# A change to a kernel

A Trainium2 kernel in raw Bass. Each change is traced through the code before it is run; then its result is given, and at the end why.

## The inputs

From the reference program:

~~~python
kernel_name = 'mk_decoder_postln_d1_seqx_r4_3af257'
~~~

The reference program's inputs, by name, type and shape:

~~~text
x: float32 [8, 256, 512]
ctx_2048: float32 [8, 256, 512]
L0_attn_cond: float32 [2, 128, 512]
L0_attn_Wq: float32 [512, 512]
L0_attn_bq: float32 [512]
L0_attn_Wkv: float32 [512, 1024]
L0_attn_bkv: float32 [1024]
L0_attn_Wp: float32 [512, 512]
L0_attn_bp: float32 [512]
L0_xattn_ln_w: float32 [512]
L0_xattn_ln_b: float32 [512]
L0_xattn_wq: float32 [2048, 512]
L0_xattn_wq_scale: float32 []
L0_xattn_q_in_scale: float32 [512]
L0_xattn_wqx: float32 [2048, 512]
L0_xattn_wqx_scale: float32 []
L0_xattn_qx_in_scale: float32 [512]
L0_xattn_wk: float32 [1024, 512]
L0_xattn_wk_scale: float32 []
L0_xattn_k_in_scale: float32 [512]
L0_xattn_wv: float32 [1024, 512]
L0_xattn_wv_scale: float32 []
L0_xattn_v_in_scale: float32 [512]
L0_xattn_w_kv_x: float32 [2048, 512]
L0_xattn_qln_w: float32 [128]
L0_xattn_qln_b: float32 [128]
L0_xattn_kln_w: float32 [128]
L0_xattn_kln_b: float32 [128]
L0_xattn_qxln_w: float32 [128]
L0_xattn_qxln_b: float32 [128]
L0_xattn_kxln_w: float32 [128]
L0_xattn_kxln_b: float32 [128]
L0_xattn_wproj: float32 [512, 4096]
L0_xattn_proj_w_scale: float32 []
L0_xattn_proj_in_scale: float32 []
L0_xattn_proj_smooth: float32 [4096]
L0_ffn_ln1_w: float32 [512]
L0_ffn_ln2_w: float32 [512]
L0_ffn_Wq: float32 [512, 512]
L0_ffn_Wk: float32 [512, 512]
L0_ffn_Wv: float32 [512, 512]
L0_ffn_Wo: float32 [512, 512]
L0_ffn_A: float32 [512, 16]
L0_ffn_B: float32 [16, 2048]
L0_ffn_W_in_base: float32 [2048, 512]
L0_ffn_W_up_base: float32 [2048, 512]
L0_ffn_W_down: float32 [512, 2048]
~~~

## The kernel

This version passes the check below. Parts that the changes do not touch are left out, as marked.

~~~python
from contextlib import ExitStack
import concourse.bass as bass
from concourse import mybir
F32 = mybir.dt.float32
F32R = mybir.dt.float32r
BF16 = mybir.dt.bfloat16
U16 = mybir.dt.uint16
ALU = mybir.AluOpType
ACT = mybir.ActivationFunctionType
AX = mybir.AxisListType
P = 128
D = 512
KB = D // P
TOK = 2048
TILES = TOK // P
NB, SEQ = 8, 256
KEYS = 256
HEADS1, HD1 = 16, 32
GROUPS, HPG, HD2 = 8, 2, 128
CATB = 2 * GROUPS * HPG
# ... lines 21 to 24 left out
def wait(eng, sem, value):
    if isinstance(value, int) and value <= 0:
        return
    eng.wait_ge(sem, value)
class Line:
    def __init__(self, eng, sem, per=0):
        self.eng, self.sem, self.per, self.base, self.k = eng, sem, per, 0, 0
    def at(self, n):
        assert self.k in (0, self.per), (self.k, self.per)
        self.base, self.k = n * self.per, 0
    def __call__(self, ins):
        ins.then_inc(self.sem, 1)
        self.k += 1
    def settle(self):
        self.eng.wait_ge(self.sem, self.base + self.k)
    def end(self):
        assert self.k == self.per, (self.k, self.per)
def f32(ap):
    return ap.bitcast(F32)
# ... lines 44 to 63 left out
def kv_stage(nc, m, kT, v_int, wp_hi, wp_lo, wq_hi, wq_lo, A):
    with ExitStack() as ctx:
# ... lines 66 to 144 left out
        def _(dve):
            line = Line(dve, dve_line)
# ... lines 147 to 149 left out
            line(nc.vector.tensor_tensor(wq_lo[:, :, :], wq[:, :, :], f32(wq_hi[:, :, :]), ALU.subtract))
# ... lines 151 to 165 left out
            line(nc.vector.tensor_scalar(kh, kh, MAGIC, MAGIC, ALU.add, ALU.subtract))
# ... lines 167 to 171 left out
            for a in range(3):
# ... lines 173 to 176 left out
                if a < 2:
                    for j in range(2):
                        kj = k_f[:, j, :].rearrange("p (h d) -> p h d", d=HD1)
                        line(nc.vector.tensor_tensor(kj, kj, k_part[:, j, :, a, :], ALU.subtract))
# ... lines 181 to 197 left out
            line(nc.vector.tensor_scalar(v_f[:, :, :], v_f[:, :, :], MAGIC, 127.0, ALU.subtract, ALU.min))
# ... lines 199 to 203 left out
            for f in range(KB):
                line(nc.vector.scalar_tensor_tensor(wp_lo[:, f, :], wp[:, f, :], v_fs[:, f:f + 1],
                                                    f32(wp_hi[:, f, :]), ALU.mult, ALU.subtract))
            line.settle()
def stage1(nc, A, x_sum):
    HG = HEADS1 // 2
    SCALE = 1.0 / HD1 ** 0.5
    with ExitStack() as outer:
# ... lines 212 to 244 left out
        pT_ps = [m.ps(f"pT_ps{i}", [P, 2, 2, 2 * P], BF16) for i in range(2)]
# ... lines 246 to 252 left out
        pT_done, pT_ready, pv_done = m.sem("pT_done"), m.sem("pT_ready"), m.sem("pv_done")
        o_ready, oT_done, oT_hi_ready, oT_ready = m.sem("o_ready"), m.sem("oT_done"), m.sem("oT_hi_ready"), m.sem("oT_ready")
        out_proj, y_ready, y_out = m.sem("out_proj"), m.sem("y_ready"), m.sem("y_out")
        head_line, tail_line, pool_line = m.sem("head_line"), m.sem("tail_line"), m.sem("pool_line")
        pool_go = m.sem("pool_go")
        block = ctx.enter_context(nc.Block())
        def tiles(eng, body):
            body(0)
            with eng.Fori(1, TILES - 1) as t:
                body(t)
            body(TILES - 1)
        @block.sync
        def _(sp):
# ... lines 266 to 268 left out
            def body(t):
                wait(sp, xT_split, t)
                sp.dma_start(xT[:, :, :], xT_d[:, :, bass.ds(t * P, P)]).then_inc(xT_in, 16)
                if not (isinstance(t, int) and t == 0):
                    sp.wait_ge(y_ready, t)
                    sp.dma_start(x_sum[bass.ds(t * P - P, P), :], y[:, :]).then_inc(y_out, 16)
                sp.dma_start(xrow[:, :], A["x"][bass.ds(t * P, P), :]).then_inc(row_in, 16)
            tiles(sp, body)
# ... lines 277 to 280 left out
        def _(pool):
            identity(nc, pool, ident[:, :], ident_ready, 0)
            identity(nc, pool, ident_f[:, :], ident_ready, 2)
            def body(t):
                pool.wait_ge(xT_in, 16 * t + 16)
                wait(pool, q_proj, t)
                pool.sem_inc(pool_go, 1)
                nc.gpsimd.tensor_scalar(xT_hi[:, :, :], xT[:, :, :], 1.0, None, ALU.mult).then_inc(pool_line, 1)
                pool.wait_ge(pool_line, t + 1)
                nc.gpsimd.tensor_tensor(xT_lo[:, :, :], xT[:, :, :], f32(xT_hi[:, :, :]), ALU.subtract
                                        ).then_inc(xT_split, 1)
            tiles(pool, body)
        @block.tensor
        def _(pe):
            def project(t):
                pe.wait_ge(xT_split, t + 1)
                wait(pe, y_ready, t - 1 if isinstance(t, int) else t - 1)
                for k in range(KB):
                    for n, (a, b) in enumerate(((xT_hi, wq_hi), (xT_hi, wq_lo), (xT_lo, wq_hi))):
                        last = nc.tensor.matmul(qp_ps[:, :], a[:, k, :], b[:, k, :], start=(k == 0 and n == 0),
                                                stop=(k == KB - 1 and n == 2))
                last.then_inc(q_proj, 1)
# ... lines 303 to 318 left out
            def transpose_p(t, g):
                pe.wait_ge(rounded, t * HG + g + 1)
                wait(pe, pT_ready, t * HG + g - 1)
                for i in range(2):
                    for kt in range(2):
                        last = nc.tensor.transpose(pT_ps[g % 2][:, i, kt, 0:P], p_q[:, g % 2, i, kt * P:(kt + 1) * P],
                                                   ident[:, :])
                last.then_inc(pT_done, 1)
            def weigh(t, g):
                pe.wait_ge(pT_ready, t * HG + g + 1)
                if g == 0:
                    wait(pe, o_ready, t)
                for i in range(2):
                    h = 2 * g + i
                    for kt in range(2):
                        last = nc.tensor.matmul(o_ps[:, h * HD1:(h + 1) * HD1], pT[:, g % 2, i, kt, :],
                                                v_int[:, kt, h * HD1:(h + 1) * HD1], start=(kt == 0), stop=(kt == 1))
                last.then_inc(pv_done, 1)
            def body(t):
                last_tile = isinstance(t, int) and t == TILES - 1
                score(t, 0)
                score(t, 1)
                for g in range(HG):
                    transpose_p(t, g)
                    if g:
                        weigh(t, g - 1)
                    if g + 2 < HG:
                        score(t, g + 2)
                    if g == 3 and not last_tile:
                        project(t + 1)
                    if g == 6 and not last_tile:
                        transpose_q(t + 1)
                weigh(t, HG - 1)
                pe.wait_ge(o_ready, t + 1)
                if not last_tile:
                    pe.wait_ge(qT_ready, t + 2)
                for k in range(KB):
                    last = nc.tensor.transpose(oT_ps[:, k * P:(k + 1) * P], o_f[:, k * P:(k + 1) * P], ident_f[:, :])
                last.then_inc(oT_done, 1)
                pe.wait_ge(oT_ready, t + 1)
                if not last_tile:
                    pe.wait_ge(q_read, t + 2)
                for k in range(KB):
                    for n, (a, b) in enumerate(((oT_hi, wp_hi), (oT_hi, wp_lo), (oT_lo, wp_hi))):
                        last = nc.tensor.matmul(qp_ps[:, :], a[:, k, :], b[:, k, :], start=(k == 0 and n == 0),
                                                stop=(k == KB - 1 and n == 2))
                last.then_inc(out_proj, 1)
            pe.wait_ge(ident_ready, 4)
            project(0)
            transpose_q(0)
            tiles(pe, body)
        @block.scalar
        def _(act):
# ... lines 372 to 375 left out
            def copy_p(t, g):
                act.wait_ge(pT_done, t * HG + g + 1)
                wait(act, pv_done, t * HG + g - 1)
                nc.scalar.copy(pT[:, g % 2, :, :, :].rearrange("p i k c -> p (i k) c"),
                               pT_ps[g % 2][:, :, :, 0:P].rearrange("p i k c -> p (i k) c")).then_inc(pT_ready, 1)
            def body(t):
                last_tile = isinstance(t, int) and t == TILES - 1
                par = t % 2
                for g in range(HG):
                    act.wait_ge(nmax_ready, t * HG + g + 1)
                    wait(act, rounded, t * HG + g - 1)
                    for i in range(2):
                        h = 2 * g + i
                        last = nc.scalar.activation(e_f[:, g % 2, i, :], s_ps[g % 2][:, i, :], ACT.Exp,
                                                    bias=nmax[:, h:h + 1], scale=q_s[:, par, h:h + 1]
                                                    if isinstance(par, int) else q_s[:, bass.ds(par, 1), h],
                                                    accum_out=den[:, h:h + 1])
                    last.then_inc(exped, 1)
                    if g:
                        copy_p(t, g - 1)
                copy_p(t, HG - 1)
                if not last_tile:
                    copy_q(t + 1)
                act.wait_ge(oT_done, t + 1)
                wait(act, out_proj, t)
                nc.scalar.copy(oT_hi[:, :, :].rearrange("p k c -> p (k c)"), oT_ps).then_inc(oT_hi_ready, 1)
            copy_q(0)
            tiles(act, body)
        @block.vector
        def _(dve):
            head = Line(dve, head_line, 8)
            tail = Line(dve, tail_line, 3 * HG + 1)
            def quantise_q(t):
                head.at(t)
                q3 = q_f[:, :].rearrange("p (h d) -> p h d", d=HD1)
                par = t % 2
                qs = q_s[:, par, :] if isinstance(par, int) else q_s[:, bass.ds(par, 1), :].rearrange("p a h -> p (a h)")
# ... lines 413 to 415 left out
                head(nc.vector.tensor_reduce(q_am[:, :], q3, axis=AX.X, op=ALU.max, apply_absolute_value=True))
                head.settle()
                head(nc.vector.tensor_scalar(q_t[:, :], q_am[:, :], SCALE / 127.0, 1e-8, ALU.mult, ALU.max))
                head.settle()
                head(nc.vector.tensor_scalar(qs, q_t[:, :], 1.0, None, ALU.mult))
                head(nc.vector.reciprocal(q_r[:, :], q_t[:, :]))
                head.settle()
                head(nc.vector.tensor_scalar(q_r[:, :], q_r[:, :], SCALE, None, ALU.mult))
                head.settle()
                head(nc.vector.tensor_tensor(q3, q3, q_r[:, :].unsqueeze(2).to_broadcast([P, HEADS1, HD1]), ALU.mult))
                head.settle()
                head(nc.vector.tensor_scalar(q_f[:, :], q_f[:, :], MAGIC, MAGIC, ALU.add, ALU.subtract))
                head.settle()
                head(nc.vector.tensor_scalar(q_rep[:, :, 0, :], q3, 127.0, -127.0, ALU.min, ALU.max))
                head.settle()
                nc.vector.tensor_copy(q_rep[:, :, 1:3, :],
                                      q_rep[:, :, 0:1, :].to_broadcast([P, HEADS1, 2, HD1])).then_inc(q_int, 1)
            def maximum(t, g):
                par = t % 2
                qs = (q_s[:, par, 2 * g:2 * g + 2] if isinstance(par, int)
# ... lines 436 to 442 left out
            def body(t):
                last_tile = isinstance(t, int) and t == TILES - 1
                tail.at(t)
                maximum(t, 0)
                for g in range(HG):
# ... lines 448 to 453 left out
                    nc.vector.tensor_scalar(p_q[:, g % 2, :, :], e_m[:, :, :], MAGIC, 255.0, ALU.subtract, ALU.min
# ... lines 455 to 466 left out
                nc.vector.tensor_tensor(oT_lo[:, :, :].rearrange("p k c -> p (k c)"), oT_ps,
                                        f32(oT_hi[:, :, :]).rearrange("p k c -> p (k c)"), ALU.subtract
# ... lines 469 to 477 left out
            tiles(dve, body)
def norm_stage(nc, stage, src, dst):
    G, EPS = 4, 1e-5
    N = TILES // G
    with ExitStack() as ctx:
# ... lines 483 to 521 left out
        def _(dve):
            for n in range(N):
# ... lines 524 to 534 left out
                for j in range(G):
                    i = n * G + j
                    last = nc.vector.tensor_scalar(y[n % 2][:, j, :], x[n % 2][:, j, :], mv[:, i, 0:1],
                                                   rstd[:, i:i + 1], ALU.subtract, ALU.mult)
# ... lines 539 to 545 left out
def prepare(nc, stage, x_d, cols_d, kinds, xq, ctx_d, c_hi, c_lo):
    EPS, J = 1e-5, TG // P
    K = len(kinds)
    with ExitStack() as ctx:
# ... lines 550 to 569 left out
        craw = m.sb("craw", [P, KB, TG]) if c_hi is not None else None
        @block.sync
        def _(sp):
            sp.dma_start(cols[:, :, :], cols_d).then_inc(consts, 16)
            for n in range(NTG):
# ... lines 575 to 577 left out
                if c_hi is not None:
# ... lines 579 to 584 left out
        def _(pool):
# ... lines 586 to 588 left out
            for n in range(NTG):
# ... lines 590 to 593 left out
                if c_hi is not None:
# ... lines 595 to 598 left out
                    nc.gpsimd.tensor_tensor(c_lo[:, :, s], craw[:, :, :], f32(c_hi[:, :, s]), ALU.subtract
# ... lines 600 to 624 left out
        def _(dve):
            line = Line(dve, line_sem)
            dve.wait_ge(consts, 16)
            line(nc.vector.reciprocal(rsc[:, :, :], cols[:, 2:6, :]))
            for n in range(NTG):
# ... lines 630 to 640 left out
                for j in range(J):
                    last = nc.vector.tensor_scalar(x[:, j, :], x[:, j, :], mv[:, j, 0:1], rstd[:, j:j + 1],
                                                   ALU.subtract, ALU.mult)
                last.then_inc(normed, 1)
                for k in range(KB):
                    u = n * KB + k
                    dve.wait_ge(lnT_ready, u + 1)
                    for i, kind in enumerate(kinds):
# ... lines 649 to 661 left out
                        last = nc.vector.tensor_tensor(xq[i][:, k, n * TG:(n + 1) * TG], t[:, :], c[:, :], ALU.subtract)
# ... lines 663 to 666 left out
def attend(nc, stage, A, w_d, sc_d, lncols_d, rsmooth_d, blk0, xq, c_hi, c_lo, cat_d):
    cross = c_hi is not None
    QW, KV = HPG * HD2, HD2
    WC = QW + 2 * KV
    J = SEQ // P
# ... lines 672 to 674 left out
    units = GROUPS * NB
    with ExitStack() as ctx:
# ... lines 677 to 682 left out
        rsm, rsmr = m.sb("rsm", [P, GROUPS * HPG]), m.sb("rsmr", [P, GROUPS * HPG])
# ... lines 684 to 694 left out
        pT_hi, pT_lo = m.sb("pT_hi", [P, 2, 4, P], F32R), m.sb("pT_lo", [P, 2, 4, P], F32R)
# ... lines 696 to 698 left out
        cat = m.sb("cat", [P, HPG, SEQ], BF16)
        pp_ps = m.ps("pp_ps", [P, J, WC])
        t_ps = m.ps("t_ps", [P, HPG * SEQ])
        s_ps = m.ps("s_ps", [P, 4, KEYS])
        pT_ps = m.ps("pT_ps", [P, 2, 4, P])
        o_ps = m.ps("o_ps", [P, HPG, SEQ])
        names = ("consts w_in w_split ident_ready projected v_hi_ready mv_ready rstd_ready normed qkT_done qkf_ready "
                 "qk_hi_ready qk_split scored nmax_ready exped rden_ready p_ready pT_done pT_hi_ready pT_ready weighed clipped "
                 "cat_ready cat_out w_hi_ready head_line tail_line y_sum scales_ready dve_go max_ready")
        S = {n: m.sem(n) for n in names.split()}
        (consts, w_in, w_split, ident_ready, projected, v_hi_ready, mv_ready, rstd_ready, normed, qkT_done, qkf_ready,
         qk_hi_ready, qk_split, scored, nmax_ready, exped, rden_ready, p_ready, pT_done, pT_hi_ready, pT_ready, weighed, clipped,
         cat_ready, cat_out, w_hi_ready, head_line, tail_line, y_sum, scales_ready, dve_go, max_ready) = S.values()
        block = ctx.enter_context(nc.Block())
# ... lines 713 to 727 stand in the diff
                    part[:, bass.ds(par, 1), k, c0:c1].rearrange("p a c -> p (a c)"))
        def ahead(g, b, n, by):
            if isinstance(n, int) and not 0 <= n + by < units:
                return None
            b += by
            return (g + b // NB if b // NB else g), b % NB, n + by
        @block.sync
        def _(sp):
            w_v = w_d.rearrange("g (k p) n -> g p k n", p=P)
            def load_w(g):
                wait(sp, w_split, KB * g)
                if isinstance(g, int):
                    sp.dma_start(w_raw[:, :, :], w_v[g]).then_inc(w_in, 16)
                else:
                    sp.dma_start(w_raw[:, :, :], w_v[bass.ds(g, 1)].rearrange("a p k n -> p (a k) n")).then_inc(w_in, 16)
            sp.dma_start(wsc[:, :, :], sc_d).then_inc(consts, 16)
            sp.dma_start(lnc[:, :], lncols_d).then_inc(consts, 16)
# ... lines 745 to 771 stand in the diff
                            last = nc.tensor.matmul(pp_ps[:, j, QW:WC], c[:, k, tok], weights(w, g, k, QW, WC),
                                                    start=(k == 0 and y == 0), stop=(k == KB - 1 and y == 2))
                last.then_inc(projected, 1)
            def transpose_qk(g, b, n, kind):
                if kind == 0:
                    pe.wait_ge(normed, J * n + J)
                    wait(pe, qkf_ready, 2 * n)
                else:
                    pe.wait_ge(qkf_ready, 2 * n + 1)
                blocks = range(4) if kind == 0 else range(4, 6)
                for i in blocks:
                    c = (i - blocks[0]) * P
                    last = nc.tensor.transpose(t_ps[:, c:c + P], qk_n[:, i, :], ident[:, :])
                last.then_inc(qkT_done, 1)
# ... lines 786 to 794 left out
            def transpose_p(n):
                pe.wait_ge(p_ready, n + 1)
                wait(pe, pT_ready, n)
                for kt in range(2):
                    for i in range(4):
                        last = nc.tensor.transpose(pT_ps[:, kt, i, :], p_n[:, i, kt * P:(kt + 1) * P], ident[:, :])
                    last.then_inc(pT_done, 1)
            def weigh(g, b, n):
                pe.wait_ge(pT_ready, n + 1)
                wait(pe, clipped, n)
                for kt in range(2):
                    for a, (v, p) in enumerate(((v_hi, pT_hi), (v_hi, pT_lo), (v_lo, pT_hi))):
                        last = nc.tensor.matmul(o_ps[:, :, :].rearrange("p h t -> p (h t)"), v[:, b % NV, kt, :],
                                                p[:, kt, :, :].rearrange("p i c -> p (i c)"),
                                                start=(kt == 0 and a == 0), stop=(kt == 1 and a == 2))
                last.then_inc(weighed, 1)
# ... lines 811 to 826 stand in the diff
                project(0, 0, 0, j)
            for kind in range(2):
                transpose_qk(0, 0, 0, kind)
            for j in range(J):
                project(0, 1, 1, j)
            rotate(pe, body)
            weigh(GROUPS - 1, NB - 1, units - 1)
        @block.scalar
        def _(act):
            def values(g, b, n, j):
                act.wait_ge(projected, J * n + j + 1)
                nc.scalar.copy(v_hi[:, b % NV, j, :], pp_ps[:, j, QW + KV:WC]).then_inc(v_hi_ready, 1)
            def affine(g, b, n, kind):
                cols = QKC[kind]
                act.wait_ge(qkT_done, 2 * n + kind + 1)
                wait(act, qk_split, 2 * n - 1 + kind)
                nc.scalar.activation(qk_f[:, cols], t_ps[:, 0:cols.stop - cols.start], ACT.Identity,
                                     bias=lnc[:, 2 * kind + 1:2 * kind + 2], scale=lnc[:, 2 * kind:2 * kind + 1]
                                     ).then_inc(qkf_ready, 1)
                act.wait_ge(qkf_ready, 2 * n + kind + 1)
                wait(act, scored, n)
                nc.scalar.copy(qk_hi[:, cols], qk_f[:, cols]).then_inc(qk_hi_ready, 1)
            def normalise_p(n, heads):
                for i in heads:
                    last = nc.scalar.mul(p_n[:, i, :], e_f[:, i, :], rden[:, i:i + 1])
                return last
            def weights_hi(g, k):
                if k == 0:
                    act.wait_ge(w_in, 16 * g + 16)
                for i, c0, c1 in KINDS:
                    last = nc.scalar.mul(weights(w_hi, g, k, c0, c1), w_raw[:, k, c0:c1], wsum[:, i, k:k + 1])
                if cross:
# ... lines 859 to 888 stand in the diff
                weights_hi(0, k)
            for j in range(J):
                values(0, 0, 0, j)
            for kind in range(2):
                affine(0, 0, 0, kind)
            for j in range(J):
                values(0, 1, 1, j)
            rotate(act, body)
        @block.gpsimd
        def _(pool):
            identity(nc, pool, ident[:, :], ident_ready, 0)
            nc.gpsimd.memset(half[:, :], -0.5).then_inc(ident_ready, 1)
            pool.wait_ge(ident_ready, 3)
            def inverse_deviation(g, b, n, j):
                pool.wait_ge(mv_ready, J * n + j + 1)
                nc.gpsimd.tensor_tensor(rstd[:, j, :], ve[:, j, :], half[:, :], ALU.pow).then_inc(rstd_ready, 1)
            def split(g, b, n, kind):
                cols = QKC[kind]
                pool.wait_ge(qk_hi_ready, 2 * n + kind + 1)
                nc.gpsimd.tensor_tensor(qk_lo[:, cols], qk_f[:, cols], f32(qk_hi[:, cols]), ALU.subtract).then_inc(qk_split, 1)
            def add_power(g, b, n):
                pool.wait_ge(clipped, n + 1)
                nc.gpsimd.tensor_tensor(yt[:, :, :], yb[:, :, :], rc[:, :, :], ALU.add).then_inc(y_sum, 1)
            def round_output(g, b, n):
                pool.wait_ge(y_sum, n + 1)
# ... lines 914 to 944 stand in the diff
                dve.sem_inc(dve_go, 1)
                for i, c0, c1 in KINDS:
                    last = nc.vector.scalar_tensor_tensor(weights(w_lo, g, k, c0, c1), w_raw[:, k, c0:c1],
                                                          wsum[:, i, k:k + 1], f32(weights(w_hi, g, k, c0, c1)),
                                                          ALU.mult, ALU.subtract)
                if cross:
                    last = nc.vector.tensor_tensor(weights(w_lo, g, k, QW, WC), w_raw[:, k, QW:WC],
                                                   f32(weights(w_hi, g, k, QW, WC)), ALU.subtract)
                last.then_inc(w_split, 1)
# ... lines 954 to 961 stand in the diff
                head(last)
                head.settle()
                dve.sem_inc(dve_go, 1)
                for i in range(3):
                    last = nc.vector.bn_aggr(mv[:, j, i, :], st[:, j, i, :])
                head(last)
                head.settle()
                nc.vector.tensor_scalar(ve[:, j, :], mv[:, j, :, 1], EPS, None, ALU.add).then_inc(mv_ready, 1)
                nc.vector.tensor_tensor(v_lo[:, b % NV, j, :], pp_ps[:, j, QW + KV:WC], f32(v_hi[:, b % NV, j, :]),
                                        ALU.subtract)
            def normalise(g, b, n, j):
                dve.wait_ge(rstd_ready, J * n + j + 1)
                wait(dve, qkT_done, 2 * n)
                for i in range(3):
# ... lines 976 to 987 stand in the diff
                wait(dve, cat_ready, n)
                for h in range(HPG):
                    r = (rsm[:, g * HPG + h:g * HPG + h + 1] if isinstance(g, int) else
                         rsm[:, bass.ds(g * HPG + h, 1)])
                    last = nc.vector.tensor_scalar(yc[:, h, :], o_ps[:, h, :], r, FP8_MAX, ALU.mult, ALU.min)
                tail(last)
                tail.settle()
                tail(nc.vector.tensor_scalar(yb[:, :, :], yc[:, :, :], -FP8_MAX, None, ALU.max))
                tail.settle()
                tail(nc.vector.tensor_scalar(rc[:, :, :].bitcast(U16), yb[:, :, :].bitcast(U16), 0x7F80, None,
                                             ALU.bitwise_and))
                tail.settle()
# ... lines 1000 to 1025 stand in the diff
            nc.vector.reciprocal(rsm[:, :], rsmr[:, :]).then_inc(scales_ready, 1)
            dve.wait_ge(scales_ready, 1)
            for k in range(KB):
                weights_lo(0, k)
            moments(0, 0, 0, 0)
            normalise(0, 0, 0, 0)
            moments(0, 0, 0, 1)
# ... lines 1033 to 1041 stand in the diff
        m = Mem(nc, ctx, "s2")
        xq = [m.sb(f"xq{i}", [P, KB, TOK], F32R) for i in range(3)]
        prepare(nc, "ps", x1, A["ln_cols"], [0, 1, 2], xq, None, None, None)
        attend(nc, "as", A, A["w_self"], A["sc_self"], A["lnc_self"], A["smooth"][0], 0, xq, None, None, cat_d)
        prepare(nc, "px", x1, A["ln_cols"], [3], xq[:1], A["ctxT"], xq[1], xq[2])
        attend(nc, "ax", A, A["w_cross"], A["sc_cross"], A["lnc_cross"], A["smooth"][1], CATB // 2, xq, xq[1], xq[2],
               cat_d)
def stage3(nc, A, x1, cat_d, x_sum):
    WB = 2
    with ExitStack() as ctx:
        m = Mem(nc, ctx, "s3")
        w_hi, w_lo = m.sb("w_hi", [P, CATB, D], F32R), m.sb("w_lo", [P, CATB, D], F32R)
        raw = [m.sb(f"raw{i}", [P, WB, D]) for i in range(2)]
        cb = [m.sb(f"cb{i}", [P, CATB, P], BF16) for i in range(2)]
        cr = [m.sb(f"cr{i}", [P, CATB, P], F32R) for i in range(2)]
# ... lines 1057 to 1109 left out
        def _(dve):
            dve.wait_ge(consts, 16)
            nc.vector.tensor_tensor(scale[:, :], sc[:, 0:1], sc[:, 1:2], ALU.mult).then_inc(scale_ready, 1)
            for i in range(NW):
# ... lines 1114 to 1117 left out
                nc.vector.tensor_tensor(w_lo[:, s, :], raw[i % 2][:, :, :], f32(w_hi[:, s, :]), ALU.subtract
# ... lines 1119 to 1127 left out
def modulation_weights(nc, A, m, qk_w, vm_w, a_w):
    with ExitStack() as ctx:
# ... lines 1130 to 1164 left out
        def _(dve):
            line = Line(dve, line_sem)
# ... lines 1167 to 1180 left out
            for (hi, lo), src in ((qk_w, raw), (vm_w, vm_f), (a_w, a_f)):
                line(nc.vector.tensor_tensor(lo[:, :, :], src[:, :, :], f32(hi[:, :, :]), ALU.subtract))
            line.settle()
def stage4(nc, A, x2, xnT_d, modh_d):
    J, NBLK = SEQ // P, KB
    SCALE, EPS = 1.0 / HD1 ** 0.5, 1e-6
    with ExitStack() as outer:
# ... lines 1188 to 1211 left out
        pT_ps = m.ps("pT_ps", [P, 2, 4, P])
        ha_ps, mod_ps = m_ps[0:RANK, 0:SEQ], m_ps[0:RANK, SEQ:2 * SEQ]
        names = ("ident_ready mask_ready x_in0 x_in1 sq_line ve_ready rstd_ready normed xT_out0 xT_out1 "
                 "fill_done fill_hi fill_split ha_done scored masked copied line_a nmax_ready exped rden_ready "
                 "p01_ready p23_ready pT_done pT_hi pT_ready weighed tanh_ready modh_ready modh_out")
        (ident_ready, mask_ready, x_in0, x_in1, sq_line, ve_ready, rstd_ready, normed, xT_out0, xT_out1,
         fill_done, fill_hi, fill_split, ha_done, scored, masked, copied, line_a, nmax_ready, exped, rden_ready,
         p01_ready, p23_ready, pT_done, pT_hi, pT_ready, weighed, tanh_ready, modh_ready, modh_out) = (
            m.sem(n) for n in names.split())
# ... lines 1221 to 1224 left out
        UNITS = 4 * NB
# ... lines 1226 to 1237 left out
        def _(sp):
# ... lines 1239 to 1250 left out
            for b in range(NB):
                if b + 2 < NB:
                    load(b + 2)
                if b + 1 < NB:
# ... lines 1255 to 1257 left out
            for i in range(2):
                sp.wait_ge(xT_out[i], 16 * NB)
            sp.wait_ge(modh_out, 16 * NB)
        @block.gpsimd
        def _(pool):
# ... lines 1263 to 1267 left out
            def normalise(u):
                pool.wait_ge(rden_ready, u + 1)
                if u:
                    pool.wait_ge(pT_done, 2 * u)
                for h in (2, 3):
                    nc.gpsimd.tensor_scalar(p_n[:, h, 0, :], e_f[:, h, 0, :], rden[:, h, 0:1], None, ALU.mult)
                    last = nc.gpsimd.tensor_scalar(p_n[:, h, 1:3, :], e_f[:, h, 1:3, :], rden[:, h, 1:2], None, ALU.mult)
                last.then_inc(p23_ready, 1)
# ... lines 1276 to 1285 left out
            normalise(0)
            for u in range(UNITS):
                b, g = u // 4, u % 4
                if u + 1 < UNITS:
                    normalise(u + 1)
                if g == 2 and b + 2 < NB:
                    power(b + 2)
        @block.tensor
        def _(pe):
# ... lines 1295 to 1328 left out
            def score(u):
# ... lines 1330 to 1334 left out
                for blk, (j, kt) in enumerate(((0, 0), (1, 0), (1, 1))):
                    for n, (z, w) in enumerate(parts):
                        for h in range(4):
                            r = slice(h * HD1, (h + 1) * HD1)
                            last = nc.tensor.matmul(s_ps[:, h, blk, :], qkT[b % 2][z][r, g, j * P:(j + 1) * P],
                                                    qkT[b % 2][w][r, KB + g, kt * P:(kt + 1) * P], start=(n == 0), stop=(n == 2))
                last.then_inc(scored, 1)
            def transpose_p(u, i):
                pe.wait_ge((p01_ready, p23_ready)[i], u + 1)
                if u or i:
                    pe.wait_ge(pT_ready, 2 * u + i)
                for h in range(2):
                    for blk in range(3):
                        last = nc.tensor.transpose(pT_ps[:, h, blk, :], p_n[:, 2 * i + h, blk, :], ident[:, :])
                last.then_inc(pT_done, 1)
            def weigh(u):
# ... lines 1351 to 1353 left out
                pe.wait_ge(pT_ready, 2 * u + 2)
# ... lines 1355 to 1368 left out
            for u in range(UNITS):
                b, g = u // 4, u % 4
                slots = SLOTS[g] if b + 1 < NB else (None, None)
# ... lines 1372 to 1375 left out
                if slots[0] is not None:
# ... lines 1377 to 1380 left out
                if slots[1] is not None:
                    fill(b + 1, slots[1])
        @block.scalar
        def _(act):
# ... lines 1385 to 1406 left out
            def copy_p(u, i):
# ... lines 1408 to 1410 left out
                nc.scalar.copy(pT[0][:, HALF[i], :, :], pT_ps[:, :, 0:3, :]).then_inc(pT_hi, 1)
# ... lines 1412 to 1422 left out
            for u in range(UNITS):
                b, g = u // 4, u % 4
                slots = SLOTS[g] if b + 1 < NB else (None, None)
# ... lines 1426 to 1435 left out
                for s in slots:
                    if s is not None:
                        keep_high(b + 1, s)
            tanh(NB - 1)
        @block.vector
        def _(dve):
            line = Line(dve, line_a)
# ... lines 1443 to 1456 left out
            def keep_low(b, s):
# ... lines 1458 to 1461 left out
                nc.vector.tensor_tensor(lo, f_ps[:, :], f32(hi), ALU.subtract).then_inc(fill_split, 1)
# ... lines 1463 to 1477 left out
            def normalise(u):
                dve.wait_ge(exped, 2 * u + 2)
                if u:
                    dve.wait_ge(p23_ready, u)
                    dve.wait_ge(pT_done, 2 * u - 1)
                nc.vector.reciprocal(rden[:, :, :], den[:, :, :]).then_inc(rden_ready, 1)
                dve.wait_ge(rden_ready, u + 1)
                for h in (0, 1):
                    nc.vector.tensor_scalar(p_n[:, h, 0, :], e_f[:, h, 0, :], rden[:, h, 0:1], None, ALU.mult)
                    last = nc.vector.tensor_scalar(p_n[:, h, 1:3, :], e_f[:, h, 1:3, :], rden[:, h, 1:2], None, ALU.mult)
                last.then_inc(p01_ready, 1)
            def split_p(u, i):
                dve.wait_ge(pT_hi, 2 * u + i + 1)
                nc.vector.tensor_tensor(pT[1][:, HALF[i], :, :].rearrange("p h a c -> p h (a c)"),
                                        pT_ps[:, :, 0:3, :].rearrange("p h a c -> p h (a c)"),
                                        f32(pT[0][:, HALF[i], :, :]).rearrange("p h a c -> p h (a c)"),
                                        ALU.subtract).then_inc(pT_ready, 1)
# ... lines 1495 to 1510 left out
            normalise(0)
            add_mask(1)
            maxima(1)
            for u in range(UNITS):
                b, g = u // 4, u % 4
                slots = SLOTS[g] if b + 1 < NB else (None, None)
                if g == 0 and b:
                    modulate(b - 1)
                split_p(u, 0)
                if u + 2 < UNITS:
                    add_mask(u + 2)
                split_p(u, 1)
                if u + 2 < UNITS:
                    maxima(u + 2)
                if slots[0] is not None:
                    keep_low(b + 1, slots[0])
                if u + 1 < UNITS:
                    normalise(u + 1)
                if slots[1] is not None:
                    keep_low(b + 1, slots[1])
                if b + 2 < NB:
# ... lines 1532 to 1535 left out
            modulate(NB - 1)
def stage5(nc, A, x2, xnT_d, modh_d, x_sum):
# ... lines 1538 to 1541 left out
    with ExitStack() as ctx:
# ... lines 1543 to 1597 left out
        def _(pool):
            for n in range(N):
# ... lines 1600 to 1604 left out
                nc.gpsimd.tensor_tensor(mr[1][:, :], mh[:, :], f32(mr[0][:, :]), ALU.subtract).then_inc(mr_ready, 1)
                for f in range(FB):
                    u = n * FB + f
                    pool.wait_ge(a_hi, u + 1)
                    nc.gpsimd.tensor_tensor(a_r[1][:, f, :], a_f[u % 2][:, :], f32(a_r[0][:, f, :]), ALU.subtract
# ... lines 1610 to 1664 left out
        def _(dve):
            def split_w(c):
# ... lines 1667 to 1674 left out
                for i in range(2):
                    for k in range(KB):
                        nc.vector.scalar_tensor_tensor(w[i][1][:, k, :], raw[i][:, k, :], ln[:, 1, k:k + 1],
                                                       f32(w[i][0][:, k, :]), ALU.mult, ALU.subtract)
                nc.vector.tensor_tensor(w[2][1][:, :, :], raw[2][:, :, :], f32(w[2][0][:, :, :]), ALU.subtract
# ... lines 1680 to 1695 left out
            nc.vector.tensor_tensor(b_w[1][:, :], b_raw[:, :], f32(b_w[0][:, :]), ALU.subtract).then_inc(b_ready, 1)
# ... lines 1697 to 1725 left out
def kernel(**inputs):
# ... lines 1727 to 1742 left out
    arrays |= {
# ... lines 1744 to 1748 left out
        "smooth": c(xa("proj_smooth").reshape(2, GROUPS * HPG, P).transpose(0, 2, 1)),
    }
    by_group = lambda a: a.reshape(GROUPS, -1, D).transpose(0, 2, 1)
    kvx = xa("w_kv_x")
    arrays["w_self"] = c(np.concatenate([by_group(xa("wq")), by_group(xa("wk")), by_group(xa("wv"))], 2))
    arrays["w_cross"] = c(np.concatenate([by_group(xa("wqx")), by_group(kvx[:GROUPS * P]), by_group(kvx[GROUPS * P:])], 2))
    def scales(names):
        last = np.stack([np.broadcast_to(xa(n + "_scale"), (P,)) for n in names] + [np.broadcast_to(xa(names[0] + "_scale"), (P,))], 1)
# ... lines 1757 to 1773 left out
~~~

## The check

Each version is built for the chip and then run in the instruction-level simulator with its race detector on. The run must end, and the outputs must be finite and agree with the reference within bounds. A version can fail by a data race, a semaphore race, a deadlock, NaN or inf, wrong values, a read of memory that it has not written, or a refusal by the build. The simulator fills memory that was never written with NaN and refuses most reads of bytes that still belong to an earlier tile.

## Change 1, to the kernel above

~~~diff
--- before.py
+++ after.py
@@ -713,15 +713,18 @@
         QKC = (slice(0, HPG * SEQ), slice(HPG * SEQ, QK))
         KINDS = ((0, 0, QW),) if cross else ((0, 0, QW), (1, QW, QW + KV), (2, QW + KV, WC))
         def rotate(eng, body):
-            body(0, 0, 0)
+            peel = 3
+            for b in range(peel):
+                body(0, b, b)
             with eng.Fori(0, GROUPS - 1) as g:
-                for b in range(1, NB):
+                for b in range(peel, NB):
                     body(g, b, g * NB + b)
-                body(g + 1, 0, g * NB + NB)
-            for b in range(1, NB):
+                for b in range(peel):
+                    body(g + 1, b, g * NB + (NB + b))
+            for b in range(peel, NB):
                 body(GROUPS - 1, b, (GROUPS - 1) * NB + b)
         def next_weights(g, b):
-            return b - 2 if 2 <= b < 2 + KB and not (isinstance(g, int) and g == GROUPS - 1) else None
+            return () if isinstance(g, int) and g == GROUPS - 1 else {3: (0,), 4: (1, 2), 5: (3,)}.get(b, ())
         def weights(part, g, k, c0, c1):
             par = g % 2
             return (part[:, par, k, c0:c1] if isinstance(par, int) else
@@ -745,27 +748,33 @@
             sp.dma_start(rsmr[:, :], rsmooth_d).then_inc(consts, 16)
             load_w(0)
             def body(g, b, n):
-                if b == 1 and not (isinstance(g, int) and g == GROUPS - 1):
+                if b == 0 and not isinstance(g, int):
                     load_w(g + 1)
                 sp.wait_ge(cat_ready, n + 1)
                 blk = blk0 + g * HPG
                 dst = (cat_d[blk:blk + HPG, :, b * SEQ:(b + 1) * SEQ] if isinstance(g, int) else
                        cat_d[bass.ds(blk, HPG), :, b * SEQ:(b + 1) * SEQ])
                 sp.dma_start(dst.rearrange("h p t -> p h t"), cat[:, :, :]).then_inc(cat_out, 16)
-            rotate(sp, body)
+            with sp.Fori(0, GROUPS - 1) as g:
+                for b in range(NB):
+                    body(g, b, g * NB + b)
+            for b in range(NB):
+                body(GROUPS - 1, b, (GROUPS - 1) * NB + b)
             sp.wait_ge(cat_out, 16 * units)
         @block.tensor
         def _(pe):
-            def project(g, b, n, j):
+            def project(g, b, n, j, share=None):
                 if b == 0 and j == 0:
                     pe.wait_ge(w_split, KB * g + KB)
                 wait(pe, normed, J * n - J + j + 1)
                 tok = slice(b * SEQ + j * P, b * SEQ + (j + 1) * P)
-                for i, c0, c1 in KINDS:
+                for i, c0, c1 in {0: KINDS[:1], 1: KINDS[1:], None: KINDS}[share]:
                     for k in range(KB):
                         for y, w in enumerate((w_hi, w_lo)):
                             last = nc.tensor.matmul(pp_ps[:, j, c0:c1], xq[i][:, k, tok], weights(w, g, k, c0, c1),
                                                     start=(k == 0 and y == 0), stop=(k == KB - 1 and y == 1))
+                if share == 0:
+                    return
                 if cross:
                     for k in range(KB):
                         for y, (c, w) in enumerate(((c_hi, w_hi), (c_hi, w_lo), (c_lo, w_hi))):
@@ -811,16 +820,18 @@
             def body(g, b, n):
                 before, after, second = (ahead(g, b, n, by) for by in (-1, 1, 2))
                 score(n)
+                if second:
+                    project(*second, 0)
                 if before:
                     weigh(*before)
                 if after:
                     transpose_qk(*after, 0)
                 if second:
-                    project(*second, 0)
+                    project(*second, 1, 0)
                 if after:
                     transpose_qk(*after, 1)
                 if second:
-                    project(*second, 1)
+                    project(*second, 1, 1)
                 transpose_p(n)
             pe.wait_ge(ident_ready, 3)
             for j in range(J):
@@ -859,30 +870,30 @@
                     last = nc.scalar.copy(weights(w_hi, g, k, QW, WC), w_raw[:, k, QW:WC])
                 last.then_inc(w_hi_ready, 1)
             def body(g, b, n):
-                after, second, k = ahead(g, b, n, 1), ahead(g, b, n, 2), next_weights(g, b)
+                after, second, ks = ahead(g, b, n, 1), ahead(g, b, n, 2), next_weights(g, b)
                 act.wait_ge(nmax_ready, n + 1)
                 for i in range(4):
                     last = nc.scalar.activation(e_f[:, i, :], s_ps[:, i, :], ACT.Exp, bias=nmax[:, i:i + 1], scale=SCALE,
                                                 accum_out=den[:, i:i + 1])
                 last.then_inc(exped, 1)
-                if after:
-                    affine(*after, 0)
+                if second:
+                    values(*second, 0)
                 act.wait_ge(rden_ready, n + 1)
                 wait(act, pT_done, 2 * n)
                 normalise_p(n, (0, 1))
-                if second:
-                    values(*second, 0)
+                if after:
+                    affine(*after, 0)
+                normalise_p(n, (2, 3)).then_inc(p_ready, 1)
                 if after:
                     affine(*after, 1)
-                normalise_p(n, (2, 3)).then_inc(p_ready, 1)
-                if k is not None:
-                    weights_hi(g + 1, k)
                 if second:
                     values(*second, 1)
                 wait(act, weighed, n)
                 for kt in range(2):
                     act.wait_ge(pT_done, 2 * n + kt + 1)
                     nc.scalar.copy(pT_hi[:, kt, :, :], pT_ps[:, kt, :, :]).then_inc(pT_hi_ready, 1)
+                for k in ks:
+                    weights_hi(g + 1, k)
             act.wait_ge(consts, 48)
             act.wait_ge(scales_ready, 1)
             for k in range(KB):
@@ -914,31 +925,29 @@
                 wait(pool, cat_out, 16 * n)
                 nc.gpsimd.tensor_tensor(cat[:, :, :], yt[:, :, :], rc[:, :, :], ALU.subtract).then_inc(cat_ready, 1)
             def body(g, b, n):
-                before, after, second = (ahead(g, b, n, by) for by in (-1, 1, 2))
-                if before:
-                    add_power(*before)
+                earlier, after, second = (ahead(g, b, n, by) for by in (-2, 1, 2))
                 if after:
-                    split(*after, 0)
+                    inverse_deviation(*after, 1)
+                if earlier:
+                    add_power(*earlier)
+                    round_output(*earlier)
                 if second:
                     inverse_deviation(*second, 0)
                 if after:
+                    split(*after, 0)
                     split(*after, 1)
-                if second:
-                    inverse_deviation(*second, 1)
-                if before:
-                    round_output(*before)
             for j in range(J):
                 inverse_deviation(0, 0, 0, j)
             for kind in range(2):
                 split(0, 0, 0, kind)
-            for j in range(J):
-                inverse_deviation(0, 1, 1, j)
+            inverse_deviation(0, 1, 1, 0)
             rotate(pool, body)
-            add_power(GROUPS - 1, NB - 1, units - 1)
-            round_output(GROUPS - 1, NB - 1, units - 1)
+            for b in (NB - 2, NB - 1):
+                add_power(GROUPS - 1, b, units - NB + b)
+                round_output(GROUPS - 1, b, units - NB + b)
         @block.vector
         def _(dve):
-            head = Line(dve, head_line, 4)
+            head = Line(dve, head_line, 2)
             tail = Line(dve, tail_line, 3)
             def weights_lo(g, k):
                 dve.wait_ge(w_hi_ready, KB * g + k + 1)
@@ -954,8 +963,7 @@
             def segment(i, j):
                 return pp_ps[:, j, i * HD2:(i + 1) * HD2]
             def moments(g, b, n, j):
-                if j == 0:
-                    head.at(n)
+                head.at(J * n + j)
                 dve.wait_ge(v_hi_ready, J * n + j + 1)
                 for i in range(3):
                     last = nc.vector.bn_stats(st[:, j, i, :], segment(i, j))
@@ -976,12 +984,12 @@
                     last = nc.vector.tensor_scalar(qk_n[:, J * i + j, :], segment(i, j), mv[:, j, i, 0:1],
                                                    rstd[:, j, i:i + 1], ALU.subtract, ALU.mult)
                 last.then_inc(normed, 1)
-            def split_p(g, b, n):
-                for kt in range(2):
-                    dve.wait_ge(pT_hi_ready, 2 * n + kt + 1)
-                    last = nc.vector.tensor_tensor(pT_lo[:, kt, :, :], pT_ps[:, kt, :, :], f32(pT_hi[:, kt, :, :]),
-                                                   ALU.subtract)
-                last.then_inc(pT_ready, 1)
+            def split_p(g, b, n, kt):
+                dve.wait_ge(pT_hi_ready, 2 * n + kt + 1)
+                last = nc.vector.tensor_tensor(pT_lo[:, kt, :, :], pT_ps[:, kt, :, :], f32(pT_hi[:, kt, :, :]),
+                                               ALU.subtract)
+                if kt:
+                    last.then_inc(pT_ready, 1)
             def clip_output(g, b, n):
                 tail.at(n)
                 dve.wait_ge(weighed, n + 1)
@@ -1000,26 +1008,29 @@
                 round_power(nc, rc[:, :, :], yb).then_inc(clipped, 1)
             def body(g, b, n):
                 before, after, second = (ahead(g, b, n, by) for by in (-1, 1, 2))
-                k = next_weights(g, b)
+                ks = next_weights(g, b)
+                if after:
+                    moments(*after, 1)
                 if before:
-                    split_p(*before)
-                if after:
-                    normalise(*after, 1)
+                    split_p(*before, 0)
                 dve.wait_ge(scored, n + 1)
                 nc.vector.tensor_reduce(mx[:, :], s_ps[:, :, :], axis=AX.X, op=ALU.max, negate=True).then_inc(max_ready, 1)
                 dve.wait_ge(max_ready, n + 1)
                 nc.vector.tensor_scalar(nmax[:, :], mx[:, :], SCALE, None, ALU.mult).then_inc(nmax_ready, 1)
                 if before:
-                    clip_output(*before)
+                    split_p(*before, 1)
+                if after:
+                    normalise(*after, 1)
                 dve.wait_ge(exped, n + 1)
                 nc.vector.reciprocal(rden[:, :], den[:, :]).then_inc(rden_ready, 1)
                 if second:
                     moments(*second, 0)
-                if k is not None:
-                    weights_lo(g + 1, k)
+                if before:
+                    clip_output(*before)
                 if second:
                     normalise(*second, 0)
-                    moments(*second, 1)
+                for k in ks:
+                    weights_lo(g + 1, k)
             dve.wait_ge(consts, 48)
             for i in range(3):
                 nc.vector.tensor_scalar(wsum[:, i, :], wsc[:, i, :], wsc[:, 3, i:i + 1], None, ALU.mult)
@@ -1033,9 +1044,9 @@
             normalise(0, 0, 0, 1)
             moments(0, 1, 1, 0)
             normalise(0, 1, 1, 0)
-            moments(0, 1, 1, 1)
             rotate(dve, body)
-            split_p(GROUPS - 1, NB - 1, units - 1)
+            for kt in range(2):
+                split_p(GROUPS - 1, NB - 1, units - 1, kt)
             clip_output(GROUPS - 1, NB - 1, units - 1)
 def stage2(nc, A, x1, cat_d):
     with ExitStack() as ctx:
~~~

### Trace

1. Hunks in diff order.
- `rotate`: peels three bodies instead of one. `next_weights`: returns tuples for b=3,4,5.
- SP: has its own loop; `load_w(g + 1)` moves to b==0 (w_raw, w_in, w_split).
- `project`: gains `share`, splitting bank j=1 of pp_ps into two visits.
- PE body: project(n+2,0) moves ahead of weigh(n-1); project(n+2,1) goes around transpose_qk(n+1,1).
- ACT body: `values`, `affine`, `normalise_p` reordered; weights_hi last.
- Pool: the output tail lags two units; inverse_deviation(.,1) moves one body later.
- DVE: head has 2 per call; split_p is per kt; moments(.,1) moves to the next body; clip_output and weights_lo move later.

2. Loop coverage. `rotate` gives n=0,1,2 as ints. The loop, g=0..6, gives 8g+3..8g+7 and then `g * NB + (NB + b)` = 8g+8..8g+10. The tail gives 59..63. First trip 3..10, last trip 51..58: all 64 appear once, in order. SP gives 0..55 in its loop and 56..63 after. `ahead(...,-2)` is None for n=0,1; b=0 gives -2//8=-1 and b=6, so the group is g-1. For n=62,63 `second` is None.

3. Weights. `next_weights` is non-empty only for b=3..5, which in the loop always carry a register g, 0..6. So groups 1..7 get k=0,(1,2),3, in order on ACT and DVE. SP loads group g+1 at b==0 after `wait(sp, w_split, KB * g)` with value 4(g+1). For g=0 the four preamble calls supply 4; for g=3 the value 16 is reached in body 21. That covers both w_raw readers, since weights_lo follows w_hi_ready. SP reaches b=0 of group g after cat_ready 8g (round_output of 8g-1, Pool body 8g+1), which needs no later weights. ACT asks w_in in body 8g+3. PE asks w_split 4(g+2) in body 8g+6, after DVE body 8g+5. The w_hi parity being overwritten was last read by project(8g-1) in PE body 8g-3. Closed.

4. `share`. With 0, `KINDS[:1]` fills columns 0:256 and returns without increment; with 1 the rest follows and `last.then_inc(projected, 1)` fires. In cross, `KINDS[1:]` is empty, but the cross block sets `last`. Could the second visit's start flag destroy the first? The Trainium skill's PSUM page says the flag clears the bits of the whole bank and not the data, and the first accumulation is finished by then. Between the visits only t_ps, another bank, is written. Both visits wait for normed 2(n+2)-2+1+1 = 2n+4, that is normalise(n+1,1), the last reader of bank 1. Closed.

5. Does the early project(n+2,0) overwrite pp_ps bank 0 too soon? It waits for normed 2n+3, normalise(n+1,0), in DVE body n-1. ACT's read was ordered by v_hi_ready and v_lo precedes normalise on the FIFO Vector queue. Bank 1, which moments(n+1,1) may be reading, is a different bank. Closed.

6. The v slots. Earlier, project(n+2,0) came after weigh(n-1) on PE; now it comes before. ACT `values(*second, 0)` may therefore write `v_hi[:, b % NV, ...]` for n+2 while weigh(n-1) reads its slot. Four units are live: n-1 to n+2. NV's line is left out. The passing code limits it: weigh(n) runs in body n+1, after values(n+2) in body n, so distance 2 must not alias, including across the wrap of b at 8. NV=2 fails that, and NV=3 puts b=6 and the next b=0 both in slot 0, also distance 2. NV=4 or 8 gives distance at least 4: slot of n+2 is that of n-2 at nearest, whose weigh is in PE body n-1, ahead of project(n+2,0). NV=5 would alias at distance 3, but it does not divide eight. With 4 or 8 the access is ordered through projected, and v_lo through v_hi_ready. Closed unless NV is odd-sized.

7. DVE counts. head.at(J*n+j) with per 2: each moments makes two `head` calls, k=2. The order is (0,0),(0,1),(1,0) in the preamble, then (n+1,1),(n+2,0) per body; body 0 starts at base 3*2=6, after three calls, and body 61 does (62,1),(63,0), base 250 and 252. rstd_ready, mv_ready and normed follow the same order: Pool's preamble does (0,0),(0,1),(1,0) and then (n+1,1),(n+2,0).

8. Wait cycle for body n. DVE moments(n+1,1) needs v_hi_ready 2n+4, ACT body n-1 (n=0: preamble values(0,1,1,1)). split_p(n-1,0) needs pT_hi_ready 2n-1, also ACT body n-1. scored n+1 needs split(n,1) in Pool body n-1, behind inverse_deviation(n+1,0), whose mv_ready comes from moments(n+1,0) in DVE body n-1; that needs only project(n+1,0) and values(n+1,0). The waits in `score` are left out but unchanged. Then normalise(n+1,1) needs Pool's first item in body n, fed by the moments at the top of DVE body n.
- ACT: exp, values(n+2,0) after project(n+2,0), rden, normalise_p, affine(n+1,0) after transpose_qk(n+1,0). PE gets there through pT_ready n and normed 2n+4, both issued by DVE ahead of its exped wait. affine(n+1,1) needs transpose_qk(n+1,1), fed by qkf_ready 2n+3. values(n+2,1) needs share 1. The pT copy needs p_ready, already given.
- DVE: moments(n+2,0) follows ACT's early values; normalise(n+2,0) waits for qkT_done 2n+4, which transpose_qk(n+1,1) supplies.
No cycle.

9. Pool lag. Does clip_output(n-1) in DVE body n starve on `wait(dve, cat_ready, n)`, value n-1? It needs round_output(n-2), now in Pool body n after inverse_deviation(n+1,1), which DVE has already fed; add_power(n-2) needs clipped n-1 from DVE body n-1; the cat_out count needs the store of n-3. Free of a cycle. That same wait keeps yb and rc until Pool has read them. At the end: clip(62) in body 63 needs round_output(61), Pool body 63; the epilogue does 62 and 63, clip(63) needing cat_ready 63 from the first; PE's weigh(63) needs clipped 63. All counts are met.

10. split_p apart. kt=0 carries no increment; pT_ready comes on kt=1, later on the Vector queue, which the Trainium skill's tensor and PSUM pages call strict FIFO. transpose_p(n) and weigh(n-1) wait for that increment. pT_lo of n-1 overwrites that of n-2 only after pT_hi_ready, which follows ACT's `wait(act, weighed, n)`, weigh(n-2). ACT copying bank kt=1 while DVE reads bank kt=0 are different banks. Closed.

11. Remaining buffers. rstd[:,1] for n+1 is written after mv_ready(n+1,1), which follows project(n+1,1)'s wait on normalise(n,1). qk_f kind 0 is overwritten after qk_split 2n+1, qk_hi after scored n+1, and qk_lo after qk_hi_ready. p_n is written after pT_done 2n; both halves precede p_ready. t_ps kind 1 waits for qkf_ready as before. No operand's engine or memory changes.

12. Weighing: no count or order fails. The riskiest access is values(n+2,0) writing v_hi while weigh(n-1) is pending; `v_hi[:, b % NV, ...]` closes it when NV is 4 or 8, which the passing distances all but force. The forecast is a pass, with a data race on v_hi as the remaining risk.

Verdict before the run: it passes the check (chance of passing: 85 in 100).

### Result

The version passed the check.

## Why change 1 passed

A near version deadlocked:

~~~text
DeadlockException: Deadlock detected!
simulate(): machine quiescent with 7 timeline(s) still parked — deadlock:
  The program has branches, so an instruction said to be still to come may never run.
  Core 0: ACT is stuck at I-23178 (FusedRegOps, just before kernel.py:868): as_w_in (Sem101) is 128 and must be >= 144. Everything found on this core that adds to it has run; SP I-2721 (DMACopy, kernel.py:745) is the last in program order.
  Core 0: SP is stuck at I-2795 (DMACopy, kernel.py:757): as_cat_ready (Sem123) is 57 and must be >= 58. PL I-5570 (TensorTensor, kernel.py:926) would add 1, but comes 3 instructions after I-5565, where PL is stuck; 6 more instructions would add to it.
[cut]
~~~

From that version to this one:

~~~diff
--- before.py
+++ after.py
@@ -725,5 +725,5 @@
                 body(GROUPS - 1, b, (GROUPS - 1) * NB + b)
         def next_weights(g, b):
-            return b - 2 if 2 <= b < 2 + KB and not (isinstance(g, int) and g == GROUPS - 1) else None
+            return () if isinstance(g, int) and g == GROUPS - 1 else {3: (0,), 4: (1, 2), 5: (3,)}.get(b, ())
         def weights(part, g, k, c0, c1):
             par = g % 2
@@ -871,5 +871,5 @@
                 last.then_inc(w_hi_ready, 1)
             def body(g, b, n):
-                after, second, k = ahead(g, b, n, 1), ahead(g, b, n, 2), next_weights(g, b)
+                after, second, ks = ahead(g, b, n, 1), ahead(g, b, n, 2), next_weights(g, b)
                 act.wait_ge(nmax_ready, n + 1)
                 for i in range(4):
@@ -893,5 +893,5 @@
                     act.wait_ge(pT_done, 2 * n + kt + 1)
                     nc.scalar.copy(pT_hi[:, kt, :, :], pT_ps[:, kt, :, :]).then_inc(pT_hi_ready, 1)
-                if k is not None:
+                for k in ks:
                     weights_hi(g + 1, k)
             act.wait_ge(consts, 48)
@@ -1009,5 +1009,5 @@
             def body(g, b, n):
                 before, after, second = (ahead(g, b, n, by) for by in (-1, 1, 2))
-                k = next_weights(g, b)
+                ks = next_weights(g, b)
                 if after:
                     moments(*after, 1)
@@ -1030,5 +1030,5 @@
                 if second:
                     normalise(*second, 0)
-                if k is not None:
+                for k in ks:
                     weights_lo(g + 1, k)
             dve.wait_ge(consts, 48)
~~~

The easiest break was the weight prefetch at the edges of the new `rotate`. With `peel = 3`, `body(g + 1, b, ...)` runs b = 0, 1, 2 inside `Fori(0, GROUPS - 1)`. On the last trip, g = 6, those bodies belong to group 7 but carry a register expression. The guard `isinstance(g, int) and g == GROUPS - 1` cannot recognise that group.

The passing line `{3: (0,), 4: (1, 2), 5: (3,)}.get(b, ())` prefetches nothing for b below 3. Bodies 3 to 5 get a register g of 0 to 6 in the loop, or the integer 7 in the tail, where the guard works.

The near version kept `b - 2 if 2 <= b < 2 + KB`. Body n = 58 (group 7, b = 2) therefore called `weights_hi(8, 0)`, which waits for w_in 16 * 8 + 16 = 144. SP loads eight groups, 16 * 8 = 128. These are the message's two values, and it finds no further adder. SP's park at cat_ready 57, needing 58, is likely downstream.

The earlier kernel's `next_weights` was safe because only b = 0 ran with `g + 1`. The deciding rule comes from the code; the message confirms it.

On a chip. No chip run of this version is shown, and a pass in the simulator leaves that open.

The trace in hindsight. The forecast was right. Step 3 decided it: `next_weights` is non-empty only for b = 3 to 5, and in the loop g is 0 to 6, so only groups 1 to 7 are prefetched. It did not spell out that group 7 arrives with a register g for b = 0 to 2. Step 6 rested on the left-out value of NV and inferred 4 or 8 from distances in the passing kernel. The pass settles, for the simulator only, the doubt about `v_hi` against `weigh(n-1)`. Step 8 left the waits inside `score` unseen; the run met no deadlock there.

To carry over. When a change peels more bodies of a rotated loop, check each guard that tests for an integer last group: list which b values reach that group through a register `g + 1`, and compare the loads they wait for with the loads issued.
